# A change to a kernel

A Trainium2 kernel in raw Bass. Each change is traced through the code before it is run; then its result is given, and at the end why.

## The inputs

From the reference program:

~~~python
kernel_name = 'mk_sandwich_d1_jaxref_r4_d31c33'
~~~

The reference program's inputs, by name, type and shape:

~~~text
L0_attn_x: float32 [1, 2048, 1024]
L0_attn_Wq: float32 [1024, 1024]
L0_attn_Wkv: float32 [1024, 512]
L0_attn_Wo: float32 [1024, 1024]
L0_attn_bo: float32 [1024]
L0_ffn_gate_Wq: int32 [2752, 512]
L0_ffn_up_Wq: int32 [2752, 512]
L0_ffn_down_Wq: int32 [1024, 1376]
L0_ffn_gate_scale: float32 [2752, 16]
L0_ffn_gate_zero: float32 [2752, 16]
L0_ffn_up_scale: float32 [2752, 16]
L0_ffn_up_zero: float32 [2752, 16]
L0_ffn_down_scale: float32 [1024, 43]
L0_ffn_down_zero: float32 [1024, 43]
~~~

## The kernel

This version passes the check below. Parts that the changes do not touch are left out, as marked.

~~~python
from contextlib import ExitStack
import concourse.bass as bass
from concourse import mybir
P = 128
BANK = 512
F32, F16, BF16, I32 = mybir.dt.float32, mybir.dt.float16, mybir.dt.bfloat16, mybir.dt.int32
ALU = mybir.AluOpType
ACT = mybir.ActivationFunctionType
AX = mybir.AxisListType
EPS = 1e-5
HEADS, GROUPS = 32, 8
QGROUP = 64
# ... lines 13 to 20 left out
def build_constants(nc, ident, identb, causal, ones, sem):
    zeroed, made = sem("consts_zeroed"), sem("consts_made")
    with nc.Block() as block:
        @block.gpsimd
        def _(pool):
# ... lines 26 to 35 left out
class RowNorm:
    def __init__(self, nc, ctx, sem, name, in_scale, out_scale):
        self.nc = nc
        self.keep, self.root_scale = in_scale ** -2, (in_scale / out_scale) ** 2
        sb = lambda n, s: ctx.enter_context(nc.sbuf_tensor(f"{name}_{n}", s, F32))
# ... lines 41 to 45 left out
    def on_vector(self, dve, r, wait_source, source, target, done):
        nc = self.nc
        for s in range(2):
            wait_source(s)
            rows = source(s)
            half = rows.shape[-1] // 2
            nc.vector.bn_stats(self.stats[:, s, 0, :], rows[:, 0:half])
            nc.vector.bn_stats(self.stats[:, s, 1, :], rows[:, half:]).then_inc(self.stats_done, 1)
        dve.wait_ge(self.stats_done, 2 * r + 2)
        dve.sem_inc(self.stats_seen, 1)
# ... lines 56 to 61 left out
        nc.vector.reciprocal(self.rstd[:], self.root[:]).then_inc(self.rstd_done, 1)
        dve.wait_ge(self.rstd_done, r + 1)
        for s in range(2):
            nc.vector.tensor_scalar(target(s), source(s), self.mv[:, s, 0:1], self.rstd[:, s:s + 1],
                                    ALU.subtract, ALU.mult).then_inc(done, 1)
# ... lines 67 to 70 left out
def project_qk(nc, x, wq, wkv, ident, x_hi, x_lo, w_hi, w_lo, wv_hi, wv_lo, qk_hi, qk_lo, sem):
    T, D = x.shape
    KC = D // P
    QK = qk_hi.shape[0]
    NB, TILES, COLS = T // BANK, BANK // P, QK // P
    VC = wv_hi.shape[2]
    RING = 5
# ... lines 78 to 86 left out
    hi_stored = [sem(f"b_hi_stored{b}") for b in range(RING)]
    lo_stored = [sem(f"b_lo_stored{b}") for b in range(RING)]
    out_scale = QS / (XS * WS)
    with ExitStack() as ctx:
        sb = lambda n, s, d=F32: ctx.enter_context(nc.sbuf_tensor("b_" + n, s, d))
        X, XN = sb("x", [P, TILES, D]), sb("xn", [P, TILES, D])
        W = sb("w", [P, WBUF, D + 2 * VC])
        HI, LO = sb("hi", [P, RING, BANK], F16), sb("lo", [P, RING, BANK], F16)
# ... lines 95 to 114 left out
        def _(sp):
            def load_tile(b, s):
                sp.dma_start(X[:, s, :], x[bass.ds((TILES * b + s) * P, P), :]).then_inc(x_loaded[s], 16)
            def body(b, first, last):
                if not last:
                    for s in range(TILES):
                        sp.wait_ge(norm_done, TILES * b + s + 1)
                        load_tile(b + 1, s)
                for c in range(COLS):
                    r = c % RING
                    sp.wait_ge(hi_done, COLS * b + c + 1)
                    sp.dma_start(qk_hi[c * P:(c + 1) * P, bass.ds(b * BANK, BANK)], HI[:, r, :]
                                 ).then_inc(hi_stored[r], 16)
                    sp.wait_ge(lo_done, COLS * b + c + 1)
                    sp.dma_start(qk_lo[c * P:(c + 1) * P, bass.ds(b * BANK, BANK)], LO[:, r, :]
                                 ).then_inc(lo_stored[r], 16)
            for s in range(TILES):
                load_tile(0, s)
            for i in range(KC):
                if i >= WBUF:
                    sp.wait_ge(w_cut_lo, 3 * (i - WBUF) + 3)
                sp.dma_start(W[:, i % WBUF, 0:D], wq[i * P:(i + 1) * P, :]).then_inc(w_loaded[i % WBUF], 16)
                sp.dma_start(W[:, i % WBUF, D:], wkv[i * P:(i + 1) * P, :]).then_inc(w_loaded[i % WBUF], 16)
# ... lines 138 to 142 left out
        def _(pe):
            def turn(b, s):
                pe.wait_ge(norm_done, TILES * b + s + 1)
                if isinstance(b, int) and b == 0:
# ... lines 147 to 150 left out
                for c in range(KC):
                    last = nc.tensor.transpose(turned_rows(b, s)[:, c * P:(c + 1) * P], XN[:, s, c * P:(c + 1) * P], ident[:])
                last.then_inc(turned, 1)
            def column_chunk(b, c, k):
                wh, wl = (w[:, k, c * P:(c + 1) * P] for w in (w_hi, w_lo))
                xh, xl = (x[:, k, bass.ds(b * BANK, BANK)] for x in (x_hi, x_lo))
                o = PS[:, c % RING, :]
# ... lines 158 to 160 left out
            def body(b, first, last):
                pe.wait_ge(x_cut_lo, TILES * b + TILES)
                if first:
                    for k in range(KC):
                        pe.wait_ge(w_cut_lo, 3 * k + 3)
                        for c in range(RING):
                            done = column_chunk(b, c, k)
                            if k == KC - 1:
                                done.then_inc(product, 1)
                for c in range(COLS):
                    if not (first and c < RING):
                        pe.wait_ge(lo_done, COLS * b + c + 1 - RING)
                        for k in range(KC):
                            done = column_chunk(b, c, k)
                        done.then_inc(product, 1)
                    if c in TURN_AFTER and not last:
                        turn(b + 1, TURN_AFTER[c])
            for s in range(TILES):
                turn(0, s)
            all_blocks(pe, body)
        @block.scalar
        def _(act):
# ... lines 183 to 186 left out
            def body(b, first, last):
                for c in range(COLS):
                    if not (first and c < RING):
                        act.wait_ge(hi_stored[c % RING], 16 * (2 * b + c // RING))
                    act.wait_ge(product, COLS * b + c + 1)
                    nc.scalar.activation(HI[:, c % RING, :], PS[:, c % RING, :], ACT.Copy, scale=out_scale
                                         ).then_inc(hi_done, 1)
                    if not last:
                        if c in NORM_AFTER:
                            norm.on_scalar(act, 2 * (b + 1) + NORM_AFTER[c])
                        if c in TURN_AFTER:
                            cut_tile(b + 1, TURN_AFTER[c])
# ... lines 199 to 202 left out
            for i in range(KC):
                act.wait_ge(w_loaded[i % WBUF], 32 * (i // WBUF) + 32)
                nc.scalar.activation(w_hi[:, i, 0:D], W[:, i % WBUF, 0:D], ACT.Copy, scale=WS).then_inc(w_cut_hi, 1)
                for kind in range(2):
                    nc.scalar.activation(columns(w_hi, wv_hi, i, kind), of_kind(W[:, i % WBUF, D:], kind),
                                         ACT.Copy, scale=WS).then_inc(w_cut_hi, 1)
            all_blocks(act, body)
        @block.vector
        def _(dve):
            def normalise_pair(b, pair):
                at = 2 * pair
                norm.on_vector(dve, 2 * b + pair, lambda s: dve.wait_ge(x_loaded[at + s], 16 * b + 16),
                               lambda s: X[:, at + s, :], lambda s: XN[:, at + s, :], norm_done)
# ... lines 216 to 219 left out
            def body(b, first, last):
                for c in range(COLS):
                    if not (first and c < RING):
                        dve.wait_ge(lo_stored[c % RING], 16 * (2 * b + c // RING))
                    dve.wait_ge(hi_done, COLS * b + c + 1)
                    nc.vector.scalar_tensor_tensor(LO[:, c % RING, :], PS[:, c % RING, :], out_scale,
                                                   HI[:, c % RING, :], ALU.mult, ALU.subtract).then_inc(lo_done, 1)
                    if not last:
                        if c in NORM_AFTER:
                            normalise_pair(b + 1, NORM_AFTER[c])
                        if c in TURN_AFTER:
                            cut_tile(b + 1, TURN_AFTER[c])
            for pair in range(2):
                normalise_pair(0, pair)
            for s in range(TILES):
                cut_tile(0, s)
            for i in range(KC):
                dve.wait_ge(w_cut_hi, 3 * i + 3)
                nc.vector.scalar_tensor_tensor(w_lo[:, i, 0:D], W[:, i % WBUF, 0:D], WS, w_hi[:, i, 0:D],
                                               ALU.mult, ALU.subtract).then_inc(w_cut_lo, 1)
                for kind in range(2):
                    nc.vector.scalar_tensor_tensor(
                        columns(w_lo, wv_lo, i, kind), of_kind(W[:, i % WBUF, D:], kind), WS, columns(w_hi, wv_hi, i, kind),
                        ALU.mult, ALU.subtract).then_inc(w_cut_lo, 1)
            all_blocks(dve, body)
def attend(nc, x_hi, x_lo, wv_hi, wv_lo, qk_hi, qk_lo, v_sb, ident, identb, causal, ones, c_hi, c_lo, sem):
    T = qk_hi.shape[1]
    D = c_hi.shape[1] * P
    HD = D // HEADS
    NT, NB, REP = T // P, T // BANK, HEADS // GROUPS
# ... lines 250 to 319 stand in the diff
        C, R, CN = sb("c", [P, 2, BANK]), sb("r", [P, BANK]), sb("cn", [P, 2, BANK])
        ST, RT = sb("st", [P, BANK]), sb("rt", [P, BANK // HD])
        S1 = ps("s1", [P, REP, BANK])
# ... lines 323 to 432 stand in the diff
                if half == 0 and i >= 2:
                    pe.wait_ge(v_done, i - 1)
                KC = x_hi.shape[1]
                for k in range(half * KC // 2, (half + 1) * KC // 2):
                    xh, xl = (x[:, k, i * P:(i + 1) * P] for x in (x_hi, x_lo))
                    o = S2[:, i % 2, 0:VC]
                    nc.tensor.matmul(o, xh, wv_hi[:, k, :], start=(k == 0), stop=False)
                    nc.tensor.matmul(o, xh, wv_lo[:, k, :], start=False, stop=False)
# ... lines 441 to 620 stand in the diff
    D = KC * P
    PAIRS = T // P // 2
    wo_loaded, bo_loaded = [sem(f"d_wo_loaded{k}") for k in range(KC)], sem("d_bo_loaded")
    wo_cut_hi, wo_cut_lo = sem("d_wo_cut_hi"), sem("d_wo_cut_lo")
    x_loaded, x1_stored = [sem(f"d_x_loaded{s}") for s in range(2)], [sem(f"d_x1_stored{s}") for s in range(2)]
    y_product, y_read, y_normed, x1_done = sem("d_y_product"), sem("d_y_read"), sem("d_y_normed"), sem("d_x1_done")
    norm_done, turned, hi_done, lo_done = sem("d_norm_done"), sem("d_turned"), sem("d_hi_done"), sem("d_lo_done")
    with ExitStack() as ctx:
        sb = lambda n, s, d=F32: ctx.enter_context(nc.sbuf_tensor("d_" + n, s, d))
        WO, BO = sb("wo", [P, 2, D]), sb("bo", [P, D])
        wo_hi, wo_lo = sb("wo_hi", [P, KC, D], F16), sb("wo_lo", [P, KC, D], F16)
        X, Y, X1, XN = (sb(n, [P, 2, D]) for n in ("x", "y", "x1", "xn"))
        y_norm = RowNorm(nc, ctx, sem, "d_y_norm", 1.0, 1.0)
        x_norm = RowNorm(nc, ctx, sem, "d_x_norm", 1.0, XS)
        YP = ctx.enter_context(nc.psum_tensor("d_yp", [P, 2, D], F32))
        XT = ctx.enter_context(nc.psum_tensor("d_xt", [P, 2, D], F32))
        raw = [t[:, s, :] for t in (WO, XN, X1, Y) for s in range(2)]
        assert len(raw) == KC
        block = ctx.enter_context(nc.Block())
        def tokens(i, s):
            return bass.ds((2 * i + s) * P, P)
        @block.sync
        def _(sp):
            def load_rows(i):
                for s in range(2):
                    sp.dma_start(X[:, s, :], x[tokens(i, s), :]).then_inc(x_loaded[s], 16)
# ... lines 647 to 652 left out
            sp.dma_start(BO[:], bo.rearrange("(o n) -> o n", o=1).broadcast_to([P, D])).then_inc(bo_loaded, 16)
            load_rows(0)
            with sp.Fori(0, PAIRS - 1) as i:
# ... lines 656 to 661 left out
        def _(pe):
            def product_chunk(i, s, k):
                ch, cl = (c[:, k, tokens(i, s)] for c in (c_hi, c_lo))
                for stat, w, a, z in ((ch, wo_hi, 1, 0), (ch, wo_lo, 0, 0), (cl, wo_hi, 0, 1)):
                    for n in range(0, D, BANK):
# ... lines 667 to 674 left out
            def turn(i):
                for s in range(2):
                    pe.wait_ge(norm_done, 2 * i + s + 1)
                    for c in range(KC):
                        last = nc.tensor.transpose(XT[:, s, c * P:(c + 1) * P], XN[:, s, c * P:(c + 1) * P],
                                                   ident[:])
# ... lines 681 to 689 left out
            with pe.Fori(2, PAIRS) as i:
# ... lines 691 to 696 left out
        def _(dve):
            def read_product(i, s):
                dve.wait_ge(y_product, 2 * i + s + 1)
                nc.vector.scalar_tensor_tensor(Y[:, s, :], YP[:, s, :], 1.0 / (CS * WS), BO[:],
                                               ALU.mult, ALU.add).then_inc(y_read, 1)
# ... lines 702 to 706 left out
            def body(i, first=False, last=False):
                read_product(i, 1)
                y_norm.on_vector(dve, i, lambda s: dve.wait_ge(y_read, 2 * i + s + 1),
                                 lambda s: Y[:, s, :], lambda s: Y[:, s, :], y_normed)
                if not first:
                    cut_turned(i - 1)
                if not last:
                    dve.wait_ge(x1_done, 2 * i + 1)
                    read_product(i + 1, 0)
                x_norm.on_vector(dve, i, lambda s: dve.wait_ge(x1_done, 2 * i + s + 1),
                                 lambda s: X1[:, s, :], lambda s: XN[:, s, :], norm_done)
            for k in range(KC):
                dve.wait_ge(wo_cut_hi, k + 1)
                nc.vector.scalar_tensor_tensor(wo_lo[:, k, :], raw[k], WS, wo_hi[:, k, :],
                                               ALU.mult, ALU.subtract).then_inc(wo_cut_lo, 1)
            dve.wait_ge(bo_loaded, 16)
            read_product(0, 0)
            body(0, first=True)
# ... lines 725 to 729 left out
        def _(act):
# ... lines 731 to 746 left out
        def _(pool):
            def residual(i, first):
                for s in range(2):
# ... lines 750 to 753 left out
                    nc.gpsimd.tensor_tensor(X1[:, s, :], X[:, s, :], Y[:, s, :], ALU.add).then_inc(x1_done, 1)
# ... lines 755 to 757 left out
def gate_and_up(nc, x2_hi, x2_lo, quantised, ident, wd_hi, wd_lo, h_hi, h_lo, sem):
    KC, T = x2_hi.shape[1], x2_hi.shape[2]
    D = KC * P
    NB = T // BANK
# ... lines 762 to 764 left out
    CHUNKS = FULL + (REST > 0)
# ... lines 766 to 775 left out
    hi_stored, lo_stored = ([sem(f"e_{n}_stored{s}") for s in range(2)] for n in ("hi", "lo"))
    FREE = 2
    with ExitStack() as ctx:
        sb = lambda n, s, d=F32: ctx.enter_context(nc.sbuf_tensor("e_" + n, s, d))
# ... lines 780 to 790 left out
        def number(chunk):
# ... lines 792 to 795 left out
        def after(chunk):
            j, parity = chunk
            return (j, 1) if parity == 0 else (j + 1, 0)
        def weights(chunk, kind):
            j, parity = chunk
            return 6 * j + 3 * parity + kind, (parity + kind) % 2
        def wait_positive(eng, signal, value):
            if not (isinstance(value, int) and value <= 0):
                eng.wait_ge(signal, value)
# ... lines 805 to 807 left out
        def table(t, kind, chunk):
# ... lines 809 to 811 left out
            at = bass.ds(number(chunk) * (P // QGROUP), n // QGROUP)
            return t[kind][:, :, at].unsqueeze(3).broadcast_to([P, KC, n // QGROUP, QGROUP])
        def grouped(ap, kind, chunk):
            rows, packed = extent(kind, chunk)
# ... lines 816 to 819 left out
        def turned_parts(kind, chunk):
# ... lines 821 to 823 left out
            at = (slice(None), kind, chunk[1], slice(None), slice(0, n))
# ... lines 825 to 841 left out
        def _(sp):
# ... lines 843 to 853 left out
            def load(chunk, kind):
                m, slot = weights(chunk, kind)
                n, c = height(chunk), number(chunk)
                rows, packed = extent(kind, chunk)
# ... lines 858 to 882 left out
        def _(pe):
            def prepare(chunk, kind):
                m, slot = weights(chunk, kind)
# ... lines 886 to 896 left out
            def multiply(chunk, coming):
                c, n, parity = number(chunk), height(chunk), chunk[1]
# ... lines 899 to 915 left out
        def _(dve):
            dve.sem_inc(h_done, FREE)
            def unpack(chunk, kind):
                m, slot = weights(chunk, kind)
                rows, packed = extent(kind, chunk)
# ... lines 921 to 930 left out
            def cut(chunk, kind):
                m, _ = weights(chunk, kind)
                psum, hi, lo = turned_parts(kind, chunk)
# ... lines 934 to 949 left out
        def _(act):
            def prepare(chunk, kind):
                m, _ = weights(chunk, kind)
                psum, hi, lo = turned_parts(kind, chunk)
# ... lines 954 to 969 left out
        def _(pool):
# ... lines 971 to 975 left out
            def prepare(chunk, kind):
                m, slot = weights(chunk, kind)
# ... lines 978 to 990 left out
def project_down(nc, h_hi, h_lo, wd_hi, wd_lo, x1_dram, out, sem):
    CHUNKS, D = wd_hi.shape[1], wd_hi.shape[2]
# ... lines 993 to 998 left out
    HALF = CHUNKS // 2
    x_loaded = [sem(f"f_x_loaded{u}") for u in range(2)]
    stored = [sem(f"f_stored{u}") for u in range(2)]
    product, normed, added, cleared = sem("f_product"), sem("f_normed"), sem("f_added"), sem("f_cleared")
    with ExitStack() as ctx:
        sb = lambda n, s, d=F32: ctx.enter_context(nc.sbuf_tensor("f_" + n, s, d))
        H_HI, H_LO = (sb(n, [P, 2, CHUNKS, BLOCK], F16) for n in ("h_hi", "h_lo"))
        X = sb("x", [P, 2, 2, D])
# ... lines 1007 to 1010 left out
        def rows(i, u):
            return bass.ds((2 * i + u) * BLOCK, BLOCK)
        @block.sync
        def _(sp):
# ... lines 1015 to 1045 left out
        def _(pe):
# ... lines 1047 to 1068 left out
        def _(dve):
            def normalise(i, u, first):
                if not first:
                    dve.wait_ge(stored[u], 16 * i)
                norm.on_vector(dve, 2 * i + u, lambda s: dve.wait_ge(product, 4 * i + 2 * u + s + 1),
                               lambda s: YP[:, u, s, :], lambda s: Z[:, u, s, :], normed)
# ... lines 1075 to 1080 left out
        def _(act):
# ... lines 1082 to 1084 left out
        def _(pool):
# ... lines 1086 to 1096 left out
def sandwich_layer(nc, x, wq, wkv, wo, bo, gate_q, up_q, down_q, gate_s, gate_z, up_s, up_z,
                   down_s, down_z, out):
    T, D = x.shape
    NT, KC = T // P, D // P
    VC = wkv.shape[1] // 2
    QK = D + VC
    inter = gate_q.shape[0]
    qk_hi, qk_lo = (nc.dram_tensor(n, (QK, T), F16).ap() for n in ("qk_hi", "qk_lo"))
    h_hi, h_lo = (nc.dram_tensor(n, (inter, T), F16).ap() for n in ("h_hi", "h_lo"))
    x1_dram = nc.dram_tensor("x1_dram", (T, D), F32).ap()
    with ExitStack() as whole:
        def sem(name):
            return whole.enter_context(nc.semaphore(name))
        def tensor(stack, name, shape, dtype, side="left"):
            return stack.enter_context(nc.sbuf_tensor(name, shape, dtype, side=side))
        ident, identb = tensor(whole, "ident", [P, P], F32), tensor(whole, "identb", [P, P], BF16)
        causal, ones = tensor(whole, "causal", [P, P], BF16), tensor(whole, "ones", [P, D // HEADS], F32)
# ... lines 1114 to 1117 left out
                v_sb = tensor(attention, "v_sb", [P, NT, VC], F32, "right")
# ... lines 1119 to 1134 left out
def kernel(**inputs):
# ... lines 1136 to 1141 left out
    for name in INPUTS:
# ... lines 1143 to 1146 left out
        args.append(nc.dram_tensor(name, a.shape, mybir.dt.from_np(a.dtype), kind="ExternalInput").ap())
    args.append(nc.dram_tensor("out", shape[1:], F32, kind="ExternalOutput").ap())
# ... lines 1149 to 1151 left out
~~~

## The check

Each version is built for the chip and then run in the instruction-level simulator with its race detector on. The run must end, and the outputs must be finite and agree with the reference within bounds. A version can fail by a data race, a semaphore race, a deadlock, NaN or inf, wrong values, a read of memory that it has not written, or a refusal by the build. The simulator fills memory that was never written with NaN and refuses most reads of bytes that still belong to an earlier tile. The race detector takes semaphore waits and drains, with what follows from them, as order. Queue order serves between TensorE's matmuls and transposes, except in the row-tile case below; on another engine it does not order a compute instruction's write after an earlier compute instruction's read, whatever the distance. It also counts as data races, when nothing orders them, two engines on one PSUM bank and 32-partition quadrant, reads included; two matmuls from different row tiles of one tiling mode into one bank and quadrant; and two Pool instructions in which different Q7 cores both read or both write the same 16 partitions, the cores being counted from each operand's start partition. A wait on an engine's compute instruction covers its earlier compute instructions. Most reads of SBUF or PSUM bytes last written under another tensor's name are refused, padding included.

## Change 1, to the kernel above

~~~diff
--- before.py
+++ after.py
@@ -250,70 +250,82 @@
     TPB = BANK // P
     STACK = 3 * HD
     RING = 5
+    HALF = BANK // 2
     exp_scale = float(HD) ** -0.5 / MS
     VC = wv_hi.shape[2]
-    assert REP * HD == P and GROUPS % 2 == 0
-    steps = [(b, k) for b in range(NB) for k in range(TPB * (b + 1))]
+    assert REP * HD == P and GROUPS % 2 == 0 and TPB == 4
+    steps, last_of, first_of = [], {}, {}
+    for b in range(NB):
+        first_of[b] = len(steps)
+        d = TPB * b
+        steps += [(b, [(k, 0, BANK, 0)]) for k in range(d + 1)]
+        steps.append((b, [(d + 1, P, 3 * P, 0), (d + 3, 3 * P, P, 3 * P)]))
+        steps.append((b, [(d + 2, 2 * P, 2 * P, 0)]))
+        last_of[b] = len(steps) - 1
     STEPS = len(steps)
-    last_of = {s: b for s, (b, k) in enumerate(steps) if k == TPB * (b + 1) - 1}
-    step_width = [BANK - max(0, k - TPB * b) * P for b, k in steps]
+    step_width = [sum(w for _, _, w, _ in parts) for _, parts in steps]
     TURN = STEPS - 3
-    EARLY = NT // 4
     tiles = [(t, u) for t in range(NT) for u in range(t // TPB + 1)]
     UNITS = len(tiles)
-    SLOTS = UNITS + 1
     def unit_width(tile):
         t, u = tile
         return min(BANK, (t + 1) * P - u * BANK)
     waiting = {w: [tile for tile in tiles if unit_width(tile) == w] for w in range(P, BANK + P, P)}
-    in_step = [[waiting[w].pop(0)] if s < TURN else [] for s, w in enumerate(step_width)]
-    narrow = [s for s in range(TPB, TURN) if step_width[s] < BANK]
-    for w in sorted(waiting, reverse=True):
-        for tile in waiting[w]:
-            in_step[next(s for s in narrow if step_width[s] == w and len(in_step[s]) == 1)].append(tile)
-    units = [tile for row in in_step for tile in row]
-    assert len(units) == UNITS and sorted(units) == tiles
-    first_in = [sum(len(row) for row in in_step[:s]) for s in range(STEPS)]
-    units_in = [range(first_in[s], first_in[s] + len(in_step[s])) for s in range(STEPS)]
-    sums_of_block, place_of, pairs = [], {}, []
+    early_in = [[] for _ in range(STEPS)]
+    late_in = [[] for _ in range(STEPS)]
+    light = [last_of[b] + d for b in range(NB - 1) for d in (3, 5)][:5]
+    for s in range(TURN):
+        if s in light:
+            if waiting[3 * P]:
+                late_in[s].append(waiting[3 * P].pop(0))
+                early_in[s].append(waiting[P].pop(0))
+            else:
+                late_in[s].append(waiting[2 * P].pop(0))
+                early_in[s].append(waiting[2 * P].pop(0))
+        elif s in (last_of[1], last_of[2]):
+            early_in[s].append(waiting[2 * P].pop(0))
+        if not late_in[s]:
+            late_in[s].append(waiting[BANK].pop(0))
+    assert not any(waiting.values()), waiting
+    units = [tile for s in range(STEPS) for tile in early_in[s] + late_in[s]]
+    assert sorted(units) == tiles
+    number = {tile: n for n, tile in enumerate(units)}
+    sums = []
     for b in range(NB):
-        first = TPB * b * (b + 1) // 2
-        last, at = first + TPB * (b + 1) - 1, 0
-        for a in range(first, last, 2):
-            if a + 1 == last or (b == NB - 1 and a == last - 3):
-                alone = [(a, 1), (a + 1, 1)]
-            else:
-                alone = [(a, 2)]
-                pairs.append(a)
-            for first_step, count in alone:
-                at = max(at, first_step + (1 if count == 1 else 4))
-                place_of[first_step] = at
-                sums_of_block.append((b, first_step, count))
-    sum_order = sorted(sums_of_block, key=lambda e: (place_of[e[1]], e[1]))
-    SUMS = len(sum_order)
-    sum_of_step = {a + i: n for n, (_, a, count) in enumerate(sum_order) for i in range(count)}
-    last_sum = {b: max(n for n, e in enumerate(sum_order) if e[0] == b) for b in range(NB)}
-    first_sum = {b: min(n for n, e in enumerate(sum_order) if e[0] == b) for b in range(NB)}
-    def sums_in(s):
-        return [n for n, e in enumerate(sum_order) if place_of[e[1]] == s]
+        first, last = first_of[b], last_of[b]
+        for a in range(first, last - 2, 2):
+            sums += [(b, a, a + 1, 0, a + 3), (b, a, a + 1, 1, a + 4)]
+        sums.append((b, last, None, 1, last + 1))
+        sums += [(b, last - 2, last - 1, 0, last + 2), (b, last - 2, last - 1, 1, last + 2)]
+    sums.sort(key=lambda e: e[4])
+    SUMS = len(sums)
+    pairs = sorted({(a, c) for _, a, c, _, _ in sums if c is not None})
+    first_sum = {b: min(n for n, e in enumerate(sums) if e[0] == b) for b in range(NB)}
+    last_sum = {b: max(n for n, e in enumerate(sums) if e[0] == b) for b in range(NB)}
+    freed_by = {}
+    for n, (_, a, c, _, _) in enumerate(sums):
+        freed_by[a] = n
+        if c is not None:
+            freed_by[c] = n
     added = sem("c_added")
+    part_added = sem("c_part_added")
     sums_done = sem("c_sums_done")
     stack_loaded = [sem(f"c_stack_loaded{p}") for p in range(2)]
     heads_loaded = [sem(f"c_heads_loaded{p}") for p in range(2)]
     max_stored = sem("c_max_stored")
     unit_done, maxed, max_done = sem("c_unit_done"), sem("c_maxed"), sem("c_max_done")
+    turn_done, row_written = sem("c_turn_done"), sem("c_row_written")
     scores_done, exp_done, pv_done = sem("c_scores_done"), sem("c_exp_done"), sem("c_pv_done")
     ctx_read, sum_read, normed = sem("c_ctx_read"), sem("c_sum_read"), sem("c_normed")
     inverted, spread = sem("c_inverted"), sem("c_spread")
-    v_product, v_done, values_ready = sem("c_v_product"), sem("c_v_done"), sem("c_values_ready")
+    v_product, v_done = sem("c_v_product"), sem("c_v_done")
     ctx_hi_done, ctx_lo_done, filled = sem("c_ctx_hi_done"), sem("c_ctx_lo_done"), sem("c_filled")
-    S2_FREE, PROB_FREE, SUM_FREE, C_FREE, CN_FREE = 2, SUMS, 1, 2, 2
+    EARLY = NT // 4
     with ExitStack() as ctx:
         sb = lambda n, s, d=F32: ctx.enter_context(nc.sbuf_tensor("c_" + n, s, d))
         ps = lambda n, s, d=F32: ctx.enter_context(nc.psum_tensor("c_" + n, s, d))
         Q, K = sb("q", [STACK + 1, 2, REP, T], F16), sb("k", [STACK + 1, 2, T], F16)
         QH, KH = sb("qh", [P, 2, T], F16), sb("kh", [P, 2, T], F16)
-        V = sb("v", [P, NT, HD])
         PROB = sb("prob", [P, RING * REP, BANK])
         MAXES, NEGMAX = sb("maxes", [P, REP, NT, NB]), sb("negmax", [P, P])
         MROW = sb("mrow", [NT * REP, P], F16)
@@ -323,110 +335,101 @@
         S2 = ps("s2", [P, 2, BANK])
         CTX, SUM = ps("ctx", [P, BANK]), ps("sum", [P, BANK])
         block = ctx.enter_context(nc.Block())
-        def diagonal(s):
-            b, k = steps[s]
-            return max(0, k - TPB * b) * P, k >= TPB * b
-        def all_groups(eng, body):
-            for parity in range(2):
-                body(0, parity)
-            with eng.Fori(1, GROUPS // 2 - 1) as i:
-                for parity in range(2):
-                    body(i, parity)
-            for parity in range(2):
-                body(GROUPS // 2 - 1, parity)
-        def is_first(g):
-            return isinstance(g, int) and g == 0
-        def is_last(g):
-            return isinstance(g, int) and g == GROUPS - 1
+        def prob(g, s, lo, hi):
+            slot = REP * ((STEPS * g + s) % RING)
+            return PROB[:, slot:slot + REP, lo:hi]
         @block.sync
         def _(sp):
-            def load_stack(g, buf):
-                qrows, krows = bass.ds(g * P, P), bass.ds(D + g * HD, HD)
+            def load_stack(g):
+                buf = g % 2
+                qrows, krows = slice(g * P, (g + 1) * P), slice(D + g * HD, D + (g + 1) * HD)
                 for row, (qs, ks) in enumerate(((qk_hi, qk_hi), (qk_lo, qk_hi), (qk_hi, qk_lo))):
                     part = slice(row * HD, (row + 1) * HD)
                     sp.dma_start(Q[part, buf], qs[qrows, :].rearrange("(h d) t -> d h t", d=HD)
                                  ).then_inc(stack_loaded[buf], 16)
                     sp.dma_start(K[part, buf], ks[krows, :]).then_inc(stack_loaded[buf], 16)
-            def load_heads(g, buf):
-                sp.dma_start(QH[:, buf, :], qk_hi[bass.ds(g * P, P), :]).then_inc(heads_loaded[buf], 16)
+            def load_heads(g):
+                buf = g % 2
+                sp.dma_start(QH[:, buf, :], qk_hi[g * P:(g + 1) * P, :]).then_inc(heads_loaded[buf], 16)
                 for h in range(REP):
-                    sp.dma_start(KH[h * HD:(h + 1) * HD, buf, :], qk_hi[bass.ds(D + g * HD, HD), :]
+                    sp.dma_start(KH[h * HD:(h + 1) * HD, buf, :], qk_hi[D + g * HD:D + (g + 1) * HD, :]
                                  ).then_inc(heads_loaded[buf], 16)
-            def store_maxima(g, buf):
-                sp.wait_ge(maxed, SLOTS * g + SLOTS)
-                sp.dma_start(Q[STACK:STACK + 1, buf].rearrange("o h (t q) -> o (h t) q", q=P),
+            def store_maxima(g):
+                sp.wait_ge(row_written, g + 1)
+                sp.dma_start(Q[STACK:STACK + 1, g % 2].rearrange("o h (t q) -> o (h t) q", q=P),
                              MROW[:, :]).then_inc(max_stored, 16)
-            load_heads(0, 0)
-            load_stack(0, 0)
-            load_heads(1, 1)
-            store_maxima(0, 0)
-            def body(i, parity):
-                g = 2 * i + parity
-                if is_last(g):
-                    return
-                if not is_first(g):
+            load_heads(0)
+            load_stack(0)
+            load_heads(1)
+            store_maxima(0)
+            for g in range(GROUPS - 1):
+                if g:
                     sp.wait_ge(scores_done, REP * STEPS * g)
-                load_stack(g + 1, 1 - parity)
-                if not (isinstance(g, int) and g >= GROUPS - 2):
-                    sp.wait_ge(maxed, SLOTS * g + SLOTS)
-                    load_heads(g + 2, parity)
-                store_maxima(g + 1, 1 - parity)
-            all_groups(sp, body)
+                load_stack(g + 1)
+                if g < GROUPS - 2:
+                    sp.wait_ge(maxed, 2 * UNITS * (g + 1))
+                    load_heads(g + 2)
+                store_maxima(g + 1)
             sp.wait_ge(max_stored, 16 * GROUPS)
         @block.tensor
         def _(pe):
-            def unit(g, buf, n):
-                t, u = units[n]
-                w = unit_width(units[n])
+            def unit(g, tile):
+                t, u = tile
+                n, buf = number[tile], g % 2
+                w = unit_width(tile)
                 diag = u == t // TPB
-                if not (is_first(g) and n == 0):
-                    pe.wait_ge(maxed, SLOTS * g + n)
-                for h in range(REP):
-                    rows = slice(h * HD, (h + 1) * HD)
-                    last = nc.tensor.matmul(S1[:, h, 0:w], QH[rows, buf, t * P:(t + 1) * P],
-                                            KH[rows, buf, u * BANK:u * BANK + w], start=True, stop=not diag)
-                if diag:
-                    for h in range(REP):
-                        last = nc.tensor.matmul(S1[:, h, w - P:w], identb[:], causal[:], start=False, stop=True)
-                last.then_inc(unit_done, 1)
+                for half in range(2):
+                    if g or n:
+                        pe.wait_ge(maxed, 2 * (UNITS * g + n) - 1 + half)
+                    for h in (2 * half, 2 * half + 1):
+                        rows = slice(h * HD, (h + 1) * HD)
+                        last = nc.tensor.matmul(S1[:, h, 0:w], QH[rows, buf, t * P:(t + 1) * P],
+                                                KH[rows, buf, u * BANK:u * BANK + w], start=True, stop=not diag)
+                    if diag:
+                        for h in (2 * half, 2 * half + 1):
+                            last = nc.tensor.matmul(S1[:, h, w - P:w], identb[:], causal[:], start=False, stop=True)
+                    last.then_inc(unit_done, 1)
             def turn_maxima(g):
                 pe.wait_ge(max_done, g + 1)
-                nc.tensor.transpose(S1[:, 0, 0:P], NEGMAX[:, :], ident[:]).then_inc(unit_done, 1)
-            def scores(g, buf, s, heads):
-                b, k = steps[s]
-                j, diag = diagonal(s)
+                nc.tensor.transpose(S1[:, 0, 0:P], NEGMAX[:, :], ident[:]).then_inc(turn_done, 1)
+            def scores(g, s, heads):
+                b, parts = steps[s]
                 for h in heads:
-                    n = REP * STEPS * g + REP * s + h
-                    pe.wait_ge(exp_done, n - 1 + S2_FREE)
-                    last = nc.tensor.matmul(S2[:, h % 2, j:BANK], K[:, buf, k * P:(k + 1) * P],
-                                            Q[:, buf, h, b * BANK + j:(b + 1) * BANK], start=True, stop=not diag)
-                    if diag:
-                        last = nc.tensor.matmul(S2[:, h % 2, j:j + P], causal[:], identb[:], start=False, stop=True)
+                    n = REP * (STEPS * g + s) + h
+                    if n >= 2:
+                        pe.wait_ge(exp_done, n - 1)
+                    for k, q, w, at in parts:
+                        diag = k >= TPB * b
+                        last = nc.tensor.matmul(S2[:, h % 2, at:at + w], K[:, g % 2, k * P:(k + 1) * P],
+                                                Q[:, g % 2, h, b * BANK + q:b * BANK + q + w],
+                                                start=True, stop=not diag)
+                        if diag:
+                            last = nc.tensor.matmul(S2[:, h % 2, at:at + P], causal[:], identb[:],
+                                                    start=False, stop=True)
                     last.then_inc(scores_done, 1)
             def products(g, s):
-                b, k = steps[s]
-                j, _ = diagonal(s)
-                if s == 0:
-                    pe.wait_ge(values_ready, g + 1)
-                pe.wait_ge(exp_done, REP * STEPS * g + REP * s + REP + S2_FREE)
-                if k == 0:
-                    pe.wait_ge(ctx_read, NB * g + b + SUM_FREE)
-                for h in range(REP):
-                    last = nc.tensor.matmul(CTX[h * HD:(h + 1) * HD, j:BANK], V[:, k, :],
-                                            PROB[:, REP * (s % RING) + h, j:BANK],
-                                            start=(k == 0), stop=(k == TPB * (b + 1) - 1))
+                b, parts = steps[s]
+                pe.wait_ge(exp_done, REP * (STEPS * g + s + 1))
+                if s == first_of[b] and NB * g + b:
+                    pe.wait_ge(ctx_read, NB * g + b)
+                for k, q, w, at in parts:
+                    for h in range(REP):
+                        last = nc.tensor.matmul(CTX[h * HD:(h + 1) * HD, q:q + w], v_sb[:, k, g * HD:(g + 1) * HD],
+                                                prob(g, s, at, at + w)[:, h, :],
+                                                start=(s == first_of[b]), stop=(s == last_of[b]))
                 last.then_inc(pv_done, 1)
-            def sums(g, place):
-                for n in sums_in(place):
-                    b, s, count = sum_order[n]
-                    j, _ = diagonal(s)
-                    if n == first_sum[b]:
-                        pe.wait_ge(sum_read, NB * g + b + SUM_FREE)
-                    if count == 2:
-                        pe.wait_ge(added, len(pairs) * g + pairs.index(s) + 1)
+            def sums_after(g, s):
+                for n, (b, a, c, half, place) in enumerate(sums):
+                    if place != s:
+                        continue
+                    if n == first_sum[b] and NB * g + b:
+                        pe.wait_ge(sum_read, NB * g + b)
+                    if c is not None:
+                        pe.wait_ge(added, 2 * (len(pairs) * g + pairs.index((a, c))) + half + 1)
+                    at = 0 if c is None else half * HALF
                     for h in range(REP):
-                        last = nc.tensor.matmul(SUM[h * HD:(h + 1) * HD, j:BANK], ones[:],
-                                                PROB[:, REP * (s % RING) + h, j:BANK],
+                        last = nc.tensor.matmul(SUM[h * HD:(h + 1) * HD, half * HALF:(half + 1) * HALF], ones[:],
+                                                prob(g, a, at, at + HALF)[:, h, :],
                                                 start=(n == first_sum[b]), stop=(n == last_sum[b]))
                     last.then_inc(sums_done, 1)
             def half_value_tile(i, half):
@@ -441,180 +444,176 @@
                     last = nc.tensor.matmul(o, xl, wv_hi[:, k, :], start=False, stop=(k == KC - 1))
                 if half:
                     last.then_inc(v_product, 1)
-            pe.sem_inc(sums_done, PROB_FREE)
             halves = [(i, half) for i in range(NT) for half in range(2)]
             for _ in range(2 * EARLY):
                 half_value_tile(*halves.pop(0))
             pe.wait_ge(heads_loaded[0], 80)
-            for n in range(UNITS):
-                unit(0, 0, n)
+            for tile in units:
+                unit(0, tile)
                 if halves:
                     half_value_tile(*halves.pop(0))
             turn_maxima(0)
             pe.wait_ge(v_done, NT)
-            def body(i, parity):
-                g = 2 * i + parity
-                more = not is_last(g)
-                pe.wait_ge(stack_loaded[parity], 96 * i + 96)
-                pe.wait_ge(max_stored, 16 * g + 16)
+            for g in range(GROUPS):
+                more = g + 1 < GROUPS
+                pe.wait_ge(stack_loaded[g % 2], 96 * (g // 2 + 1))
+                pe.wait_ge(max_stored, 16 * (g + 1))
                 if more:
-                    pe.wait_ge(heads_loaded[1 - parity], 80 * (i + parity) + 80)
+                    pe.wait_ge(heads_loaded[(g + 1) % 2], 80 * ((g + 1) // 2 + 1))
                 for s in range(STEPS):
-                    ns = list(units_in[s]) if more else []
-                    scores(g, parity, s, (0, 1))
+                    scores(g, s, (0, 1))
                     if s:
                         products(g, s - 1)
-                    if ns and s and sums_in(s):
-                        unit(g + 1, 1 - parity, ns.pop(0))
-                    scores(g, parity, s, (2, 3))
-                    sums(g, s)
-                    for n in ns:
-                        unit(g + 1, 1 - parity, n)
-                    if more and s == TURN:
-                        turn_maxima(g + 1)
-                products(g, STEPS - 1)
-                sums(g, STEPS)
-            all_groups(pe, body)
+                    elif g:
+                        products(g - 1, STEPS - 1)
+                    if more:
+                        for tile in early_in[s]:
+                            unit(g + 1, tile)
+                    scores(g, s, (2, 3))
+                    if more:
+                        for tile in late_in[s]:
+                            unit(g + 1, tile)
+                        if s == TURN:
+                            turn_maxima(g + 1)
+                    if g:
+                        sums_after(g - 1, s + STEPS)
+                    sums_after(g, s)
+            products(GROUPS - 1, STEPS - 1)
+            for s in range(STEPS, STEPS + 3):
+                sums_after(GROUPS - 1, s)
         @block.scalar
         def _(act):
-            act.sem_inc(exp_done, S2_FREE)
-            act.sem_inc(ctx_read, SUM_FREE)
             for i in range(NT):
                 act.wait_ge(v_product, i + 1)
                 nc.scalar.activation(v_sb[:, i, :], S2[:, i % 2, 0:VC], ACT.Copy, scale=1.0 / (XS * WS)
                                      ).then_inc(v_done, 1)
-            def read_context(g, b, s):
-                act.wait_ge(pv_done, STEPS * g + s + 1)
-                act.wait_ge(normed, NB * g + b - 1 + C_FREE)
+            def read_context(g, b):
+                n = NB * g + b
+                act.wait_ge(pv_done, STEPS * g + last_of[b] + 1)
+                if n >= 2:
+                    act.wait_ge(normed, n - 1)
                 nc.scalar.activation(C[:, b % 2, :], CTX[:, :], ACT.Copy, scale=CS).then_inc(ctx_read, 1)
-            with act.Fori(0, GROUPS) as g:
+            for g in range(GROUPS):
                 for s in range(STEPS):
-                    j, _ = diagonal(s)
-                    before = sum_of_step[s - RING] + SUMS if s >= RING else sum_of_step[s - RING + STEPS]
-                    act.wait_ge(sums_done, SUMS * g + before + 1)
+                    w = step_width[s]
+                    if s >= RING:
+                        act.wait_ge(sums_done, SUMS * g + freed_by[s - RING] + 1)
+                    elif g:
+                        act.wait_ge(sums_done, SUMS * (g - 1) + freed_by[s - RING + STEPS] + 1)
                     for h in range(REP):
-                        act.wait_ge(scores_done, REP * STEPS * g + REP * s + h + 1)
-                        nc.scalar.activation(PROB[:, REP * (s % RING) + h, j:BANK], S2[:, h % 2, j:BANK], ACT.Exp,
+                        act.wait_ge(scores_done, REP * (STEPS * g + s) + h + 1)
+                        nc.scalar.activation(prob(g, s, 0, w)[:, h, :], S2[:, h % 2, 0:w], ACT.Exp,
                                              scale=exp_scale).then_inc(exp_done, 1)
-                    if s - 1 in last_of:
-                        read_context(g, last_of[s - 1], s - 1)
-                read_context(g, NB - 1, STEPS - 1)
+                    for b in range(NB - 1):
+                        if s == last_of[b] + 1:
+                            read_context(g, b)
+                    if g and s == 0:
+                        read_context(g - 1, NB - 1)
+            read_context(GROUPS - 1, NB - 1)
         @block.vector
         def _(dve):
-            def unit(g, n):
-                t, u = units[n]
-                dve.wait_ge(unit_done, SLOTS * g + n + 1)
-                nc.vector.tensor_reduce(MAXES[:, :, t, u], S1[:, :, 0:unit_width(units[n])],
-                                        AX.X, ALU.max).then_inc(maxed, 1)
+            def unit(g, tile):
+                t, u = tile
+                n = UNITS * g + number[tile]
+                for half in range(2):
+                    dve.wait_ge(unit_done, 2 * n + half + 1)
+                    heads = slice(2 * half, 2 * half + 2)
+                    nc.vector.tensor_reduce(MAXES[:, heads, t, u], S1[:, heads, 0:unit_width(tile)],
+                                            AX.X, ALU.max).then_inc(maxed, 1)
             def join_maxima(g):
-                dve.wait_ge(maxed, SLOTS * g + UNITS)
+                dve.wait_ge(maxed, 2 * UNITS * (g + 1))
+                if g:
+                    dve.wait_ge(turn_done, g)
                 nc.vector.tensor_reduce(NEGMAX[:, 0:NT * REP], MAXES[:].rearrange("p h t u -> p (h t) u"),
                                         AX.X, ALU.max, negate=True).then_inc(max_done, 1)
             def write_maxima(g):
-                if not is_first(g):
+                if g:
                     dve.wait_ge(max_stored, 16 * g)
-                dve.wait_ge(unit_done, SLOTS * g + SLOTS)
+                dve.wait_ge(turn_done, g + 1)
                 nc.vector.tensor_scalar(MROW[:, :], S1[0:NT * REP, 0, 0:P], 1.0 / MS, None, ALU.mult
-                                        ).then_inc(maxed, 1)
-            dve.sem_inc(sum_read, SUM_FREE)
-            dve.sem_inc(normed, C_FREE)
+                                        ).then_inc(row_written, 1)
+            def invert_piece(g, b, i):
+                n = NB * g + b
+                if i == 0:
+                    dve.wait_ge(sums_done, SUMS * g + last_sum[b] + 1)
+                    nc.vector.transpose(ST[:, :], SUM[:, :]).then_inc(sum_read, 1)
+                elif i == 1:
+                    dve.wait_ge(sum_read, n + 1)
+                    nc.vector.reciprocal(RT[:, :], ST[:, 0:BANK:HD]).then_inc(inverted, 1)
+                elif i == 2:
+                    dve.wait_ge(inverted, n + 1)
+                    if n:
+                        dve.wait_ge(normed, n)
+                    nc.vector.transpose(R[:, :], RT[:].rearrange("p (c o) -> p c o", o=1)
+                                        .broadcast_to([P, BANK // HD, HD])).then_inc(spread, 1)
+                else:
+                    if n >= 2:
+                        dve.wait_ge(ctx_lo_done, n - 1)
+                    dve.wait_ge(ctx_read, n + 1)
+                    dve.wait_ge(spread, n + 1)
+                    nc.vector.tensor_tensor(CN[:, b % 2, :], C[:, b % 2, :], R[:], ALU.mult).then_inc(normed, 1)
             nc.vector.memset(MAXES[:], LEAST)
             nc.vector.memset(NEGMAX[:], 0.0)
             nc.vector.memset(K[STACK:STACK + 1, :, :], MS).then_inc(filled, 1)
             dve.wait_ge(filled, 1)
-            for n in range(UNITS):
-                unit(0, n)
+            for tile in units:
+                unit(0, tile)
             join_maxima(0)
             write_maxima(0)
-            PIECES = 3
-            def invert_piece(g, b, i):
-                n = NB * g + b
-                if i == 0:
-                    dve.wait_ge(sums_done, SUMS * g + last_sum[b] + 1 + PROB_FREE)
-                    nc.vector.transpose(ST[:, :], SUM[:, :]).then_inc(sum_read, 1)
-                elif i == 1:
-                    dve.wait_ge(sum_read, n + 1 + SUM_FREE)
-                    nc.vector.reciprocal(RT[:, :], ST[:, 0:BANK:HD]).then_inc(inverted, 1)
-                else:
-                    dve.wait_ge(inverted, n + 1)
-                    dve.wait_ge(normed, n + C_FREE)
-                    nc.vector.transpose(R[:, :], RT[:].rearrange("p (c o) -> p c o", o=1)
-                                        .broadcast_to([P, BANK // HD, HD])).then_inc(spread, 1)
-            def normalise(g, b):
-                n = NB * g + b
-                dve.wait_ge(ctx_lo_done, n - 1 + CN_FREE)
-                dve.wait_ge(ctx_read, n + 1 + SUM_FREE)
-                dve.wait_ge(spread, n + 1)
-                nc.vector.tensor_tensor(CN[:, b % 2, :], C[:, b % 2, :], R[:], ALU.mult).then_inc(normed, 1)
-            def body(i, parity):
-                g = 2 * i + parity
-                more = not is_last(g)
-                left = [] if is_first(g) else [(g - 1, NB - 1, i) for i in range(PIECES + 1)]
-                def one_piece():
-                    if left:
-                        of, b, i = left.pop(0)
-                        if i < PIECES:
-                            invert_piece(of, b, i)
-                        else:
-                            normalise(of, b)
-                if more:
-                    dve.wait_ge(max_done, g + 1)
+            for g in range(GROUPS):
+                more = g + 1 < GROUPS
                 for s in range(STEPS):
-                    if s - 2 in last_of:
-                        left += [(g, last_of[s - 2], i) for i in range(PIECES + 1)]
-                    one_piece()
+                    for b in range(NB):
+                        i = s - last_of[b] - 3
+                        if 0 <= i < 4:
+                            invert_piece(g, b, i)
+                        elif g and 0 <= i + STEPS < 4:
+                            invert_piece(g - 1, b, i + STEPS)
                     if more:
-                        for n in units_in[s]:
-                            unit(g + 1, n)
-                            if n == UNITS - 1:
-                                join_maxima(g + 1)
+                        for tile in early_in[s] + late_in[s]:
+                            unit(g + 1, tile)
                         if s == TURN:
+                            join_maxima(g + 1)
                             write_maxima(g + 1)
-                assert not left
-            all_groups(dve, body)
-            for i in range(PIECES):
+            for i in range(4):
                 invert_piece(GROUPS - 1, NB - 1, i)
-            normalise(GROUPS - 1, NB - 1)
         @block.gpsimd
         def _(pool):
-            def take_values(g):
-                nc.gpsimd.tensor_copy(V[:, :, :], v_sb[:, :, bass.ds(g * HD, HD)]).then_inc(values_ready, 1)
             def cut_context(g, b):
                 n = NB * g + b
                 at = slice(b * BANK, (b + 1) * BANK)
-                pool.wait_ge(normed, n + 1 + C_FREE)
+                pool.wait_ge(normed, n + 1)
                 nc.gpsimd.tensor_copy(c_hi[:, g, at], CN[:, b % 2, :]).then_inc(ctx_hi_done, 1)
                 pool.wait_ge(ctx_hi_done, n + 1)
                 nc.gpsimd.tensor_tensor(c_lo[:, g, at], CN[:, b % 2, :], c_hi[:, g, at], ALU.subtract
                                         ).then_inc(ctx_lo_done, 1)
-            def add_pair(g, n):
-                a = pairs[n]
-                j, _ = diagonal(a + 1)
+            def add(g, a, c, lo, hi, shift):
+                one, two = prob(g, a, lo, hi), prob(g, c, lo + shift, hi + shift)
+                return nc.gpsimd.tensor_tensor(one, one, two, ALU.add)
+            def add_pair(g, a, c):
                 pool.wait_ge(pv_done, STEPS * g + a + 1)
-                pool.wait_ge(exp_done, REP * (STEPS * g + a + 2) + S2_FREE)
-                for h in range(REP):
-                    one, two = (PROB[:, REP * (t % RING) + h, j:BANK] for t in (a, a + 1))
-                    last = nc.gpsimd.tensor_tensor(one, one, two, ALU.add)
-                last.then_inc(added, 1)
-            pool.sem_inc(ctx_lo_done, CN_FREE)
-            pool.wait_ge(v_done, NT)
-            take_values(0)
-            def body(g, first_group):
+                pool.wait_ge(exp_done, REP * (STEPS * g + c + 1))
+                if len(steps[c][1]) == 1:
+                    for half in range(2):
+                        add(g, a, c, half * HALF, (half + 1) * HALF, 0).then_inc(added, 1)
+                else:
+                    b = steps[c][0]
+                    add(g, a, c, P, HALF, -P).then_inc(added, 1)
+                    add(g, a, c, HALF, BANK, -P).then_inc(part_added, 1)
+                    pool.wait_ge(part_added, NB * g + b + 1)
+                    add(g, a, c, 3 * P, BANK, 0).then_inc(added, 1)
+            for g in range(GROUPS):
                 cuts = {}
-                for b in range(NB - 1):
-                    last = TPB * (b + 1) * (b + 2) // 2 - 1
-                    cuts[min(a for a in pairs if a >= last + 5)] = (g, b)
-                for n, a in enumerate(pairs):
+                for b in range(NB):
+                    ready = last_of[b] + 6
+                    if ready < STEPS:
+                        cuts[min(a for a, _ in pairs if a + 2 >= ready)] = (g, b)
+                    elif g:
+                        cuts[min(a for a, _ in pairs if a + 2 >= ready - STEPS)] = (g - 1, b)
+                for a, c in pairs:
                     if a in cuts:
                         cut_context(*cuts[a])
-                    add_pair(g, n)
-                    if n == 0 and not first_group:
-                        cut_context(g - 1, NB - 1)
-                pool.wait_ge(pv_done, STEPS * g + STEPS)
-                take_values((g + 1) % GROUPS)
-            body(0, True)
-            with pool.Fori(1, GROUPS) as g:
-                body(g, False)
+                    add_pair(g, a, c)
             cut_context(GROUPS - 1, NB - 1)
 def project_context(nc, c_hi, c_lo, wo, bo, x, x1_dram, ident, x2_hi, x2_lo, sem):
     KC, T = c_hi.shape[1], c_hi.shape[2]
~~~

### Trace

1. Hunks.
   - Scheduling tables: `steps` becomes lists of parts; a combined step holds key tiles d+1 and d+3. `early_in`, `late_in`, `sums` and `freed_by` are new. `part_added`, `turn_done` and `row_written` are added; `values_ready`, `V` and the FREE offsets go.
   - Sync: static group loop, `store_maxima` waits `row_written`.
   - Tensor: units in two head halves (S1 banks 0-1, then 2-3), packed scores in S2, `v_sb` as stationary operand, SUM by 256-column halves.
   - Scalar: exp into `prob`, context reads. Vector: halved maxima, four-piece inversion. Pool: two or three adds per pair, moved cuts.

2. Tables. The printed input list gives T=2048. With NB=4, NT=16, blocks have 3, 7, 11 and 15 steps, so STEPS=36, `last_of`=2, 9, 20, 35 and TURN=33. Tiles number 40: 28 of width 512 and four each of 384, 256 and 128. `light`=5, 7, 12, 14, 23: four steps take 384+128, the fifth takes 256+256. Steps 9 and 20 take one 256 each. The other 33-5=28 steps take 512. `waiting` empties exactly, so the asserts hold; the exact fit supports NB=4.

3. Packed scores. In one S2 bank, key d+1 goes to columns 0:384 with its causal add at 0:128, then key d+3 opens with `start=True` at 384:512. Does that second start destroy the first part? The Trainium skill's PSUM page says it clears bits over the bank, not data. The first group's add is already issued, and matmuls land in issue order. The exp therefore reads 512 valid columns. Bank reuse: score n waits `exp_done` at n-1, which covers exp n-2, the last reader of that bank; n<2 follows the `v_done` wait at NT.

4. Context products. CTX columns q:q+w take `prob(g,s,at,at+w)`. The first step of each block is full width with start set, each head in its own quadrant. `products(first_of[b])` waits `ctx_read` at NB*g+b. The scalar engine reads block b at s=last_of[b]+1, and those products come at last_of[b]+2, so no cycle forms. `v_sb` is written under its own name before PE's wait on `v_done` at NT, which replaces the removed `values_ready`.

5. Pair adds. For block 0 the pair is (0,1), step 1 combined. The first add puts two[0:128] into one[128:256], the second two[128:384] into one[256:512], the third two[384:512] into one[384:512]. The second and third overlap at 384:512; `pool.wait_ge(part_added, NB * g + b + 1)` sits between. There is one such pair per block, so the count is right. Each branch raises `added` twice, matching `2 * (...) + half + 1`. Before writing slot a, Pool waits for its product and for the exps of c. All operands start at partition 0, so no different Q7 cores meet.

6. Sums. Block 0 gives (2,None,half 1) at place 3, then (0,1) halves at 4. Only the first has start; half 0 then finds its bits cleared and overwrites, as the same PSUM page allows. Step 2 stores query columns 256:512 at 0:256, and `at = 0 if c is None` reads exactly those. Blocks do not interleave: block 0 ends at 4, block 1 spans 6-11, block 2 13-22, block 3 24-37. Places 36 and 37 run at s=0,1 of the next group, before its place 3. At the end, `range(STEPS, STEPS + 3)` finishes them.

7. Ring reuse. Exp at s waits `freed_by[s-5]`. For a pair (a,a+1) the last sum is at a+4, so s=a+5 needs place s-1. Wrapped: s=0 needs step 31 at place 35, s=2 needs step 33 at place 37, which is PE's s=1. Each sum is also after the products of both slots: c's products are issued at a+2. `added` covers Pool's reads of c. No early overwrite is found.

8. Maxima halves. Tile N half 0 waits `maxed` 2N-1, half 1 waits 2N: the same pair of banks of tile N-1 has been reduced. DVE waits 2N+1 and 2N+2. Both engines use early then late order, so `number` agrees. Within a bank, each head keeps one 32-row tile; the causal matmul is of another tiling mode.

9. S1 bank 0 after the turn. Unit 0 of the next group waits only `maxed`, which no longer counts the MROW write. Can it overwrite the transpose before DVE reads it? PE starts each group with `pe.wait_ge(max_stored, 16 * (g + 1))`; that DMA was issued after `row_written` g+1. The read is ordered.

10. MAXES. The old wait on `max_done` at the group start is gone, leaving same-engine writes after `join_maxima` reads. `write_maxima` waits `turn_done` g+1, and PE raised that after waiting `max_done` g+1. The chain orders the later reduces. NEGMAX is guarded by `turn_done` g; MROW by `max_stored` 16*g.

11. DVE inversion. At s=5 with g>0, block order puts `invert_piece(g,0,0)` before piece 3 of (g-1,3). Does that cycle with Pool? Piece 0 needs sums at place 4, hence pair (0,1) only. The cut of (g-1,3) is keyed at a=3, after that pair, so it does not block. ST is rewritten after `inverted` was awaited at s=4. RT is rewritten after `spread`, R after `normed`, CN after `ctx_lo_done` n-1.

12. Other cuts: (g,0) at a=7 needs DVE s=8, while pair (7,8) is first summed at 11; (g,1) at a=14 needs s=15, pair summed at 17; (g,2) at a=25 needs s=26, pair summed at 28. Pool's pause never blocks the PE steps DVE needs. SUM's next first writes at 6, 13 and 24 follow DVE reads at 5, 12 and 23; the next group's place 3 follows s=2.

13. Sync. `load_stack(g+1)` overwrites the buffer of g-1 after `scores_done` 144g. `load_heads(g+2)` waits `maxed` 80(g+1), all units of g. Thresholds 96 and 80 per load match six and five DMAs. Each later load follows PE's wait on the earlier one, so no mixed completions meet a wait.

14. Counts after dropping the initial increments: `exp_done`, `sums_done`, `sum_read`, `ctx_read`, `normed`, `ctx_lo_done` waits all lose their offsets, with guards for the first uses. C reuse waits `normed` n-1. Removing `V` frees SBUF; the semaphores grow by a net two, and the total cannot be formed.

15. Weighing: no fault follows from the printed lines. The riskiest new access is the unit write into S1 bank 0 after the turn, closed by the `max_stored` wait at each group's start; next is the overlapping third add, closed by `part_added`. The forecast is a pass, with remaining doubt on the length of the hand-built schedule.

Verdict before the run: it passes the check (chance of passing: 84 in 100).

### Result

The version passed the check. It also gave the right result on a Trainium2 chip.

## Why change 1 passed

A near version failed with a data race:

~~~text
RaceCondition: Single-core race (core 0)
WRITE(c_prob) without proper synchronization with prior op READ(c_prob) which is PE instruction #2439, but this WRITE is only synchronized with PE instructions through #2436.
Prior Instruction I-3809 :  PE Matmult wait:S[c_exp_done]>=144 out=[dt.float32@c_ctx_set+256:[[512, 32], [1, 256]]] in=[dt.float32@c_prob_set:[[10240, 128], [1, 256]], dt.float32@v_sb_set+3584:[[4096, 128], [1, 32]]] start_tensor_calc=False stop_tensor_calc=True tile_size=(128, 32) tile_position=(0, 0) 
[cut]
~~~

From that version to this one (the hunks that bear on the fault; 3 others are left out):

~~~diff
--- before.py
+++ after.py
@@ -336,6 +336,7 @@
         CTX, SUM = ps("ctx", [P, BANK]), ps("sum", [P, BANK])
         block = ctx.enter_context(nc.Block())
-        def prob(s, lo, hi):
-            return PROB[:, REP * (s % RING):REP * (s % RING + 1), lo:hi]
+        def prob(g, s, lo, hi):
+            slot = REP * ((STEPS * g + s) % RING)
+            return PROB[:, slot:slot + REP, lo:hi]
         @block.sync
         def _(sp):
@@ -415,5 +416,5 @@
                     for h in range(REP):
                         last = nc.tensor.matmul(CTX[h * HD:(h + 1) * HD, q:q + w], v_sb[:, k, g * HD:(g + 1) * HD],
-                                                prob(s, at, at + w)[:, h, :],
+                                                prob(g, s, at, at + w)[:, h, :],
                                                 start=(s == first_of[b]), stop=(s == last_of[b]))
                 last.then_inc(pv_done, 1)
@@ -502,5 +503,5 @@
                     for h in range(REP):
                         act.wait_ge(scores_done, REP * (STEPS * g + s) + h + 1)
-                        nc.scalar.activation(prob(s, 0, w)[:, h, :], S2[:, h % 2, 0:w], ACT.Exp,
+                        nc.scalar.activation(prob(g, s, 0, w)[:, h, :], S2[:, h % 2, 0:w], ACT.Exp,
                                              scale=exp_scale).then_inc(exp_done, 1)
                     for b in range(NB - 1):
~~~

The easiest place to break was the five-slot PROB ring at a group boundary. The code decides it: `slot = REP * ((STEPS * g + s) % RING)` numbers slots across groups, and the scalar wait also goes five steps back across the boundary, `freed_by[s - RING + STEPS]`. STEPS is 36, so step 0 of group 1 takes ring slot 1, as step 31 did, and the wait names step 31.

The near version used `s % RING`. Step 0 of group 1 then took ring slot 0, last held by step 35, while the wait still named step 31. The reported read fits step 35: `c_exp_done` at least 144 is 4 × 36, and `v_sb` offset 3584 with a row of 4096 is key tile 14, output columns 256 on, PROB offset 0. The write is likely the exp of step 0, head 0, in group 1. Its `scores_done` wait covers two matmuls of head 0. Two of head 1 follow, then this product, which fits 2436 and 2439. The message supplies the rule: the write was ordered only through 2436.

The kernel before the change used `s % RING` safely because its STEPS was 4 + 8 + 12 + 16 = 40, a multiple of 5.

The trace in hindsight. The forecast was right. Step 7 decided it for the ring: it matched the wait at s=0 to step 31 at place 35. It never computed the slots, 36 mod 5, so the reason why step 31 holds the same slot stayed unstated, and step 15 ranked another access as riskiest. Step 2 found that the exact fit supports NB=4; the message bears it out, since 144 is 4 × 36 and a `v_sb` row of 4096 is 16 × 256. The simulator pass settles the doubt over the length of the schedule for these inputs. Step 14 left the semaphore total open, and the build accepted it.

To carry over. When a change alters the number of steps per group, take it modulo the ring depth: if the remainder is not zero, check that the reuse wait at the group boundary covers the slot's last holder; here it does because the slot index counts across groups as the reuse wait does.
